# Transformer layer with conditioned normalization, grouped-query attention and a GELU MLP

A Trainium2 kernel in raw Bass, and a series of changes to it. Each change is traced through the code, then its result is given.

The kernel runs an attention half and then an MLP half over eight sequences of 512 tokens, with one instruction program per engine and explicit semaphores between them. In the attention half a front stage splits and multiplies the weights, normalizes the first inputs and builds the condition columns; then each sequence is worked through in beats over four key groups, four key tiles and four query heads. Keys and queries are split into high and low parts and stacked by DMA into `k_stack` and `q_stack`, whose rows `STACK:SHIFT` carry ones against the negated row maxima, so that one matmul gives shifted scores for `ACT.Exp`. TensorE fills the PSUM banks, ScalarE and VectorE empty them, GPSIMD adds probabilities and residuals, and the sync queue moves data. Hand-overs are counted semaphores, with most targets computed from the sequence, group and tile indices.

## The inputs

The reference program's inputs, by name, type and shape:

~~~text
x: float32 [8, 512, 512]
cond_1024: float32 [8, 512]
L0_cond_wq: float32 [512, 512]
L0_cond_wk: float32 [128, 512]
L0_cond_wv: float32 [128, 512]
L0_cond_wo: float32 [512, 512]
L0_cond_w1: float32 [2048, 512]
L0_cond_b1: float32 [2048]
L0_cond_w2: float32 [512, 2048]
L0_cond_b2: float32 [512]
L0_cond_wc: float32 [3072, 512]
L0_cond_bc: float32 [3072]
~~~

## The kernel

This version passes the check below. Parts that the changes do not touch are left out, as marked.

~~~python
import concourse.bass as bass
from concourse import mybir
from contextlib import ExitStack
P = 128
B, N, D = 8, 512, 512
HKV, R, HD = 4, 4, 32
DFF = 2048
TT = N // P
KD = D // P
NJ = DFF // P
RING = 3
WEIGHTS_AHEAD = 2
NC = 4 * KD
SH1, SC1, SH2, SC2 = (i * KD for i in range(4))
EPS = 1e-5
SCORE_SCALE = 1.0 / float(HD) ** 0.5
STACK = 3 * HD
SHIFT = STACK + 2
LOW_ROW = 32
SILU = LOW_ROW + B
BEATS = HKV * TT * R
FILL = {
# ... lines 23 to 39 left out
LAST_FILL = {
# ... lines 41 to 57 left out
GROUP = TT * R
PV_AT = {(1, 1): (-2, -1), (2, 3): (0, 1)}
PV_COPY = (1, 1)
SUM_AT = (1, 1)
LN_AT = (2, 0)
INVERT_AT = (2, 1)
REFINE_AT = (2, 2)
RECIP_AT = (2, 2)
DIVIDE_AT = (2, 3)
HIGH_AT = (3, 0)
LOW_AT = (3, 3)
TURN_BEAT = 10
TWO_ROWS = 6
ACT_LAG, DVE_LAG, COPY_LAG, TURN_LAG = 1, 2, 2, 3
STATS_AT = (40, 41, 43, 44)
MOMENTS_AT = 51
EPS_AT = 51
SHIFT_AT = 54
NORM_AT = (54, 55, 59, 63)
COND_AT = 2
RESID_AFTER = {0: (0,), 1: (1,), 2: (2, 3)}
TAKER = {"T": "dve", "V": "act", "K": "dve", "Q": "dve", "O": "dve"}
def parts_of(token):
    if token == "VT" or token[0] == "T":
        return token, range(1)
    name = token.rstrip("abcd")
    return name, ["abcd".index(c) for c in token[len(name):]]
# ... lines 85 to 90 left out
def ended(n, has_last, has_next):
    return [name for name, quarters in fill(n, has_last, has_next)
            if name == "VT" or name[0] == "T" or KD - 1 in quarters]
FRONT = """
# ... lines 95 to 101 left out
RAW, EARLY = 4, 22
class Units:
    def __init__(self, order, base):
        self.at = {name: i for i, name in enumerate(order)}
        self.order, self.base = order, base
    def bank(self, name):
        return self.at[name] % 2
    def ready(self, name):
        return self.base["all"] + (self.at[name] + 1)
    def taken(self, name):
        who = TAKER[name[0]]
        mine = [n for n in self.order if TAKER[n[0]] == who]
        return self.base[who] + (mine.index(name) + 1)
    def after(self):
        return {k: self.base[k] + n for k, n in sizes(self.order).items()}
def sizes(order):
    return {"all": len(order), "act": sum(TAKER[n[0]] == "act" for n in order),
            "dve": sum(TAKER[n[0]] == "dve" for n in order)}
def seq_order(has_last, has_next):
    return [name for n in range(BEATS) for name in ended(n, has_last, has_next)]
def before_units():
    return Units([n for t in FRONT if t[0] in "TKQV" for n, quarters in [parts_of(t)] if n[0] == "T" or KD - 1 in quarters],
                 {"all": 0, "act": 0, "dve": 0})
# ... lines 125 to 131 left out
def after_units():
    return Units(["O0", "O1", "O2", "O3"], seq_units(B - 1, True, False).after())
ROWS = R * TT
# ... lines 135 to 142 left out
ROW_ITEMS = row_items()
AHEAD = sum(1 for beat in ROW_ITEMS for ahead, _ in beat if ahead == 2)
def row_no(b, g, i):
    return b * (HKV * (ROWS + 1)) + (g * (ROWS + 1) + i)
def layer_kernel(nc, x, cond, wq, wk, wv, wo, w1, b1, w2, b2, wc, bc, out):
    f32, f32r = mybir.dt.float32, mybir.dt.float32r
    ALU, ACT, AX = mybir.AluOpType, mybir.ActivationFunctionType, mybir.AxisListType
    x1_dram = nc.dram_tensor("x1_scratch", (B, N, D), f32, kind="Internal").ap()
    gate_dram = nc.dram_tensor("gate_scratch", (B, 2, D), f32, kind="Internal").ap()
    def seq_dram(t, b):
        return t[bass.ds(b, 1), :, :].rearrange("a (t p) d -> p (a t) d", p=P)
    def as_f32(ap):
        return ap.bitcast(f32)
    with ExitStack() as ctx:
        def sb(stack, name, shape, dt=f32):
            return stack.enter_context(nc.sbuf_tensor(name, shape, dt))
        def ps(stack, name, shape, dt=f32):
            return stack.enter_context(nc.psum_tensor(name, shape, dt))
        def sem(name):
            return ctx.enter_context(nc.semaphore(name))
# ... lines 163 to 180 left out
        def load_weights(sp, j):
            sp.dma_start(as_f32(spare[j % RING][0][:, :]), w1[j * P:j * P + P, :]).then_inc(w_loaded[j % RING], 16)
            sp.dma_start(as_f32(spare[j % RING][1][:, :]).rearrange("p (o i) -> p o i", o=KD),
                         w2[:, j * P:j * P + P].rearrange("(o p) i -> p o i", p=P)).then_inc(w_loaded[j % RING], 16)
# ... lines 185 to 197 left out
        with nc.Block() as block:
            @block.sync
            def _(sp):
                first[0](sp)
                second[0](sp)
            @block.gpsimd
            def _(pool):
                first[1](pool)
                second[1](pool)
            @block.scalar
            def _(act):
                first[2](act, weights_high)
                second[2](act)
            @block.vector
            def _(dve):
                first[3](dve, weights_low)
                second[3](dve)
            @block.tensor
            def _(pe):
                first[4](pe, turn_weights)
                second[4](pe)
def attention(nc, f32, f32r, ALU, ACT, AX, sb, ps, sem, as_f32, seq_dram, ident, cond_cols, bias_cols, neg_half, norm_bufs,
              norm_sems, spare, resid, gate_now, gated, x1_stored, load_weights, wk_t, wv_t, x, cond, wq, wk, wv, wo,
              b1, wc, bc, x1_dram, gate_dram):
    xa, stats, mean_var, var_eps, rstd, shift_col, cond_now, h = norm_bufs
    x_loaded, stats_done, moments_done, eps_added, rstd_ready, shift_ready, normed = norm_sems
    with ExitStack() as st:
        k_part, q_part = spare[0], spare[1:]
        scaled_mean = sb(st, "scaled_mean", [P, TT])
        v_full = sb(st, "v_full", [P, N])
        v = sb(st, "v", [P, TT, P])
        k_stack = sb(st, "k_stack", [P, HKV, N], f32r)
        q_stack = sb(st, "q_stack", [P, HKV, R, N], f32r)
        neg_max = sb(st, "neg_max", [P, 2, ROWS])
        max_row = [sb(st, f"max_row{i}", [ROWS, P], f32r) for i in range(2)]
        probs = [sb(st, f"probs{i}", [P, R, N]) for i in range(TT)]
        probs_sum = sb(st, "probs_sum", [P, R, N])
        ones = sb(st, "ones", [P, HD])
        inverse = sb(st, "inverse", [P, N])
        attn_raw = sb(st, "attn_raw", [P, N])
        attn = [sb(st, f"attn{i}", [P, HKV + 1, N], f32r) for i in range(2)]
        key_bank = [ps(st, f"key_bank{i}", [P, N]) for i in range(2)]
        row_bank = [ps(st, f"row_bank{i}", [P, N]) for i in range(2)]
        proj_bank = [ps(st, f"proj_bank{i}", [P, N]) for i in range(2)]
        pv_bank = ps(st, "pv_bank", [P, N])
        sum_bank = ps(st, "sum_bank", [P, N])
        silu_both = sb(st, "silu_both", [P, KD, SILU], f32r)
        b1_rows = sb(st, "b1_rows", [NJ, P])
        wq_t = [sb(st, f"wq_t{i}", [P, KD, D], f32r) for i in range(2)]
        wo_t = [sb(st, f"wo_t{i}", [P, KD, D], f32r) for i in range(2)]
        c_row = silu_row = v_full[0:B, :]
        raw = {"c0": probs[0][:, :, :], "c1": probs[1][:, :, :], "q": probs[2][:, :, :], "c2": probs[3][:, :, :],
               "o": probs[0][:, :, :], "c3": probs_sum[:, :, :], "c4": resid[:, :, :], "c5": probs[1][:, :, :],
               "k": as_f32(spare[2][0][:, :]).rearrange("p (o d) -> p o d", o=1),
               "v": as_f32(spare[2][1][:, :]).rearrange("p (o d) -> p o d", o=1)}
        wc_t = [[q_stack[:, 3, 0, :], q_stack[:, 3, 3, :]], [q_stack[:, 3, 1, :], q_stack[:, 2, 2, :]],
                [q_stack[:, 3, 2, :], q_stack[:, 2, 3, :]]]
        cond_rows = [t[0:B, :] for t in (gate_now[:, :], v[:, :, :].rearrange("p t n -> p (t n)"), gated[0][:, :], inverse[:, :],
                                      attn_raw[:, :], gated[1][:, :])]
        w_dst = {"q": wq_t, "k": wk_t, "v": wv_t, "o": wo_t}
        weights = [t[1:].split(".") for t in FRONT if t[0] == "W"]
        weights = [(which, int(kt)) for which, kt in weights]
        products = [u for u, (which, _) in enumerate(weights) if which[0] == "c"]
        TURNED = [0, 1, 3, 4]
        row_ready, row_taken = sem("row_ready"), sem("row_taken")
        consts_ready = sem("consts_ready")
        cond_copied = sem("cond_copied")
        modulated, h_hi, k_hi, q_hi = sem("modulated"), sem("h_hi"), sem("k_hi"), sem("q_hi")
        k_stacked = [sem(f"k_stacked{g}") for g in range(HKV)]
        q_stacked = [[sem(f"q_stacked{i}{r}") for r in range(R)] for i in range(2)]
        max_hi, max_stacked = sem("max_hi"), sem("max_stacked")
        keys_scored, exp_done, pv_done, pv_copied = sem("keys_scored"), sem("exp_done"), sem("pv_done"), sem("pv_copied")
        added, sums_ready, log_done, inverse_ready = sem("added"), sem("sums_ready"), sem("log_done"), sem("inverse_ready")
        sums_taken, refined_done, attn_scaled = sem("sums_taken"), sem("refined_done"), sem("attn_scaled")
        attn_hi, attn_split = sem("attn_hi"), sem("attn_split")
        mean_scaled = sem("mean_scaled")
        gate_loaded, resid_loaded, x1_added = sem("gate_loaded"), sem("resid_loaded"), sem("x1_added")
        w_banks = key_bank + row_bank
        cond_bank, small_bank = sum_bank, pv_bank
        SILU_AT, B1_AT = len(TURNED) * KD * B, len(TURNED) * KD * B + KD * B
        proj_ready = sem("proj_ready")
        proj_taken = {"act": sem("proj_taken_act"), "dve": sem("proj_taken_dve")}
        ident_zero, ident_ready, half_ready = sem("ident_zero"), sem("ident_ready"), sem("half_ready")
        c_loaded, b1_loaded = sem("c_loaded"), sem("b1_loaded")
        bias_loaded = [sem(f"bias_loaded{i}") for i in range(6)]
        raw_loaded = {n: sem(f"raw_loaded_{n}") for n in raw}
        silu_zero, silu_done, silu_turned, silu_hi, silu_split = (sem("silu_zero"), sem("silu_done"), sem("silu_turned"),
# ... lines 285 to 289 left out
        def w_bank(u):
            return w_banks[u % RAW if u < EARLY else u % 2]
        def w_back(u):
            return max([p for p in range(u) if w_bank(p) is w_bank(u)], default=None)
        def w_of(token):
            which, kt = token[1:].split(".")
            return weights.index((which, int(kt)))
# ... lines 297 to 303 left out
        STACKED = 3 * 16
        def group_no(b, g):
            return b * HKV + g
        def attn_at(i, b, g):
            if b == B - 1:
                return wq_t[i][:, g, :]
            return attn[i][:, HKV if b % 2 == 1 and g == 0 else g, :]
        def gpsimd_last(g, u):
            sums = [(g * GROUP + (kt + 1) * R, "sum", kt) for kt in range(1, adds_in(B - 1) + 1)]
            ends = [(n + 2, "resid", int(name[1])) for n in range(BEATS) for name in ended(n, True, False) if name[0] == "O"]
            return sorted(sums + [e for e in ends if e[0] // GROUP == g or (g == HKV - 1 and e[0] >= BEATS)])
        def adds_in(b):
            return TT - 2 if b == B - 1 else TT - 1
        def adds_no(b, g):
            return b * HKV * (TT - 1) + g * adds_in(b)
        def after_bank(tt):
            return None if tt < 2 else row_bank[tt - 2]
        def tile_no(b, g, kt):
            return b * (HKV * TT) + (g * TT + kt)
        def exps_no(b, g, kt):
            return b * (HKV * TT * R) + (g * TT + kt) * R
        def queries_stacked(b, g):
            return b * (HKV // 2 * STACKED) + (g // 2 + 1) * STACKED
        def rowed(b, g, has_next):
            if g < HKV:
                return b, g
            return (b + 1, g - HKV) if has_next else None
        def rows_in(b, n, has_next):
            g, beat = divmod(n, GROUP)
            found = [(rowed(b, g + ahead, has_next), i) for ahead, i in ROW_ITEMS[beat]]
            return [(*to, i) for to, i in found if to]
# ... lines 335 to 341 left out
        def store_x1(sp, b):
            sp.wait_ge(x1_added, b * TT + TT)
            sp.dma_start(seq_dram(x1_dram, b), resid[:, :, :]).then_inc(x1_stored, 16)
        def on_sync(sp):
            def load_x(src, b):
                sp.dma_start(xa[:, :, :], seq_dram(src, b)).then_inc(x_loaded, 16)
            def load_resid(b):
                if b > 0:
# ... lines 350 to 353 left out
            def stack_k(g):
                for row, part in ((0, 0), (1, 0), (2, 1)):
                    sp.dma_start(as_f32(k_stack[HD * row:HD * row + HD, g, :]),
                                 as_f32(k_part[part][HD * g:HD * g + HD, :])).then_inc(k_stacked[g], 16)
            def stack_q(u, g):
                sp.wait_ge(proj_taken["dve"], u.taken(f"Q{g}"))
                for r in range(R):
                    for row, part in ((0, 0), (1, 1), (2, 0)):
                        sp.dma_start(as_f32(q_stack[HD * row:HD * row + HD, g, r, :]),
                                     as_f32(q_part[g % 2][part][HD * r:HD * r + HD, :])).then_inc(q_stacked[g % 2][r], 16)
            def stack_max(b, g):
                sp.wait_ge(row_taken, row_no(b, g, ROWS) + 1)
                for part in range(2):
                    row = as_f32(q_stack[STACK + part:STACK + part + 1, g, :, :])
                    sp.dma_start(row.rearrange("o r n -> o (r n)"), as_f32(max_row[part][:, :])).then_inc(max_stacked, 16)
            def load_raw(name, w):
                sp.dma_start(raw[name], w.rearrange("(o p) i -> p o i", p=P)).then_inc(raw_loaded[name], 16)
            def load_part(i):
                load_raw(f"c{i}", wc[D * i:D * i + D, :])
            def load_bias(i):
                sp.dma_start(cond_rows[i], bc[D * i:D * i + D].rearrange("(a d) -> a d", a=1).partition_broadcast(B)
                             .rearrange("p a d -> p (a d)")).then_inc(bias_loaded[i], 16)
# ... lines 376 to 412 left out
            def sequence(b, has_last, has_next, is_second_last=False):
                u = seq_units(b, has_last, has_next)
                if has_last:
                    sp.wait_ge(keys_scored, exps_no(b, 0, 0))
                stack_k(3)
                stack_q(seq_units(b - 1, b > 1, True) if has_last else before_units(), 2)
                stack_max(b, 1)
                sp.wait_ge(keys_scored, exps_no(b, 1, 0))
                stack_q(u, 3)
                if has_last:
# ... lines 423 to 432 left out
                if has_next:
                    sp.wait_ge(keys_scored, exps_no(b, 2, 0))
                    stack_k(1)
                    stack_q(u, 0)
                stack_max(b, 3)
                if has_next:
                    sp.wait_ge(keys_scored, exps_no(b, 3, 0))
                    stack_k(2)
                    stack_q(u, 1)
# ... lines 442 to 459 left out
        def on_gpsimd(pool):
            def rstd_of(b):
                pool.wait_ge(eps_added, b + 1)
                nc.gpsimd.tensor_tensor(rstd[:, :], var_eps[:, :], neg_half[:, :], ALU.pow).then_inc(rstd_ready, 1)
                pool.wait_ge(rstd_ready, b + 1)
                nc.gpsimd.tensor_tensor(scaled_mean[:, :], mean_var[:, :, 0], rstd[:, :], ALU.mult).then_inc(mean_scaled, 1)
            def add_probs(b, g, kt):
                pool.wait_ge(exp_done, exps_no(b, g, kt) + R)
                if kt > 1:
                    pool.wait_ge(added, adds_no(b, g) + (kt - 1))
                first_in = probs[0] if kt == 1 else probs_sum
                nc.gpsimd.tensor_tensor(probs_sum[:, :, :], first_in[:, :, :], probs[kt][:, :, :],
                                        ALU.add).then_inc(added, 1)
            def add_resid(b, tt, u):
                if tt == 0:
                    pool.wait_ge(resid_loaded, b * 16 + 16)
                pool.wait_ge(proj_taken["dve"], u.taken(f"O{tt}"))
                nc.gpsimd.tensor_tensor(resid[:, tt, :], resid[:, tt, :], gated[tt % 2][:, :],
                                        ALU.add).then_inc(x1_added, 1)
            def before():
                nc.gpsimd.memset(ident[:, :], 0.0).then_inc(ident_zero, 1)
                pool.wait_ge(ident_zero, 1)
                nc.gpsimd.affine_select(out=ident[:, :], in_=ident[:, :], compare_op=ALU.not_equal, fill=1.0,
                                        base=0, pattern=[[-1, P]], channel_multiplier=1).then_inc(ident_ready, 1)
                nc.gpsimd.memset(as_f32(silu_both[:, :, :]), 0.0).then_inc(silu_zero, 1)
                nc.gpsimd.memset(neg_half[:, :], -0.5).then_inc(half_ready, 1)
                pool.wait_ge(half_ready, 1)
                nc.gpsimd.memset(as_f32(k_stack[STACK:SHIFT, :, :]), 1.0).then_inc(consts_ready, 1)
                pool.wait_ge(consts_ready, 1)
                nc.gpsimd.memset(ones[:, :], 1.0).then_inc(consts_ready, 1)
                rstd_of(0)
                rstd_of(1)
            def sequence(b, has_last, has_next):
                u = seq_units(b, has_last, has_next)
                for g in range(HKV):
                    if has_last or g > 0:
                        pool.wait_ge(sums_ready, group_no(b, g))
                    if not has_next:
                        for _, what, i in gpsimd_last(g, u):
                            if what == "resid":
                                add_resid(b - 1, i, u)
                            elif g < HKV - 1:
                                add_probs(b, g, i)
                        continue
                    for kt in range(1, adds_in(b) + 1):
                        add_probs(b, g, kt)
                    if g == HKV - 2:
                        rstd_of(b + 2)
                    if has_last:
                        for tt in RESID_AFTER.get(g, ()):
                            add_resid(b - 1, tt, u)
            def after(b):
                for tt in range(TT):
                    add_resid(b, tt, after_units())
            sequences(pool, before, sequence, after)
        def on_scalar(act, weights_high):
            def copy_cond(b):
# ... lines 517 to 522 left out
            def add_eps(b):
                act.wait_ge(moments_done, b * TT + TT)
                nc.scalar.activation(var_eps[:, :], mean_var[:, :, 1], ACT.Copy, bias=EPS).then_inc(eps_added, 1)
            def shift_of(b):
                act.wait_ge(mean_scaled, b + 1)
                nc.scalar.activation(shift_col[:, :], scaled_mean[:, :], ACT.Copy, scale=-1.0).then_inc(shift_ready, 1)
            def norm(b, tt):
                if tt == 0:
                    act.wait_ge(shift_ready, b + 1)
                nc.scalar.activation(xa[:, tt, :], xa[:, tt, :], ACT.Identity, scale=rstd[:, tt:tt + 1],
                                     bias=shift_col[:, tt:tt + 1]).then_inc(normed, 1)
# ... lines 534 to 541 left out
            def h_high(b, u, kt):
                act.wait_ge(modulated, b * KD + (kt + 1))
                nc.scalar.activation(h[0][:, kt, :], proj_bank[u.bank(f"T{kt}")][:, :], ACT.Copy).then_inc(h_hi, 1)
            def k_high(b, u, is_first=False):
                act.wait_ge(proj_ready, u.ready("K"))
                if not is_first:
                    act.wait_ge(k_stacked[HKV - 1], b * STACKED)
                nc.scalar.activation(k_part[0][:, :], proj_bank[u.bank("K")][:, :], ACT.Copy).then_inc(k_hi, 1)
# ... lines 550 to 556 left out
            def take_v(u):
                act.wait_ge(proj_ready, u.ready("V"))
                nc.scalar.activation(v_full[:, :], proj_bank[u.bank("V")][:, :], ACT.Copy).then_inc(proj_taken["act"], 1)
# ... lines 560 to 571 left out
            def exp(b, g, kt, r, has_last):
                if r == 0 and (has_last or g > 0):
# ... lines 574 to 577 left out
                    else:
                        act.wait_ge(sums_ready, group_no(b, g))
                act.wait_ge(keys_scored, exps_no(b, g, kt) + (r + 1))
                nc.scalar.activation(probs[kt][:, r, :], key_bank[r % 2][:, :], ACT.Exp).then_inc(exp_done, 1)
            def copy_pv(b, g, is_first=False):
                act.wait_ge(pv_done, tile_no(b, g, TT - 1) + 1)
                if not is_first:
                    act.wait_ge(attn_scaled, group_no(b, g))
                nc.scalar.activation(attn_raw[:, :], pv_bank[:, :], ACT.Copy).then_inc(pv_copied, 1)
            def log_sums(b, g, is_first=False):
                n = group_no(b, g)
                act.wait_ge(sums_ready, n + 1)
                if not is_first:
                    act.wait_ge(refined_done, n)
                nc.scalar.activation(inverse[:, :], sum_bank[:, :], ACT.Ln).then_inc(log_done, 1)
            def invert(b, g):
                act.wait_ge(log_done, group_no(b, g) + 1)
                nc.scalar.activation(inverse[:, :], inverse[:, :], ACT.Exp, scale=-1.0).then_inc(inverse_ready, 1)
            def attn_high(b, g):
                act.wait_ge(attn_scaled, group_no(b, g) + 1)
                nc.scalar.activation(attn_at(0, b, g), sum_bank[:, :], ACT.Copy).then_inc(attn_hi, 1)
# ... lines 599 to 682 left out
            def sequence(b, has_last, has_next):
                u = seq_units(b, has_last, has_next)
                for n in range(BEATS):
                    beat(b, n, u, has_last, has_next)
# ... lines 687 to 694 left out
        def on_vector(dve, weights_low):
            def tile_stats(b, tt):
                if tt == 0:
                    dve.wait_ge(x_loaded, b * 16 + 16)
                nc.vector.bn_stats(stats[:, tt, :], xa[:, tt, :]).then_inc(stats_done, 1)
            def moments(b):
                for tt in range(TT):
                    nc.vector.bn_aggr(mean_var[:, tt, :], stats[:, tt, :]).then_inc(moments_done, 1)
            def h_low(b, kt, u):
                dve.wait_ge(h_hi, b * KD + (kt + 1))
                nc.vector.tensor_tensor(h[1][:, kt, :], proj_bank[u.bank(f"T{kt}")][:, :], as_f32(h[0][:, kt, :]),
                                        ALU.subtract).then_inc(proj_taken["dve"], 1)
            def k_low(b, u):
                dve.wait_ge(k_hi, b + 1)
                nc.vector.tensor_tensor(k_part[1][:, :], proj_bank[u.bank("K")][:, :], as_f32(k_part[0][:, :]),
                                        ALU.subtract).then_inc(proj_taken["dve"], 1)
            def q_low(b, g, u):
                dve.wait_ge(q_hi, group_no(b, g) + 1)
                nc.vector.scalar_tensor_tensor(out=q_part[g % 2][1][:, :], in0=proj_bank[u.bank(f"Q{g}")][:, :],
                                               scalar=SCORE_SCALE, in1=as_f32(q_part[g % 2][0][:, :]),
                                               op0=ALU.mult, op1=ALU.subtract).then_inc(proj_taken["dve"], 1)
            def row_max(b, g, i):
                dve.wait_ge(row_ready, row_no(b, g, i) + 1)
                nc.vector.tensor_reduce(out=neg_max[:, g % 2, i:i + 1], in_=row_bank[(g + i) % 2][:, :], op=ALU.max,
                                        axis=AX.X, negate=True).then_inc(row_taken, 1)
            def max_low(b, g):
                dve.wait_ge(max_hi, group_no(b, g) + 1)
                nc.vector.tensor_tensor(max_row[1][:, :], row_bank[g % 2][0:ROWS, 0:P],
                                        as_f32(max_row[0][:, :]), ALU.subtract).then_inc(row_taken, 1)
            def refine(b, g):
                dve.wait_ge(inverse_ready, group_no(b, g) + 1)
                nc.vector.tensor_tensor(sum_bank[:, :], sum_bank[:, :], inverse[:, :], ALU.mult).then_inc(sums_taken, 1)
            def reciprocal(b, g):
                dve.wait_ge(sums_taken, group_no(b, g) + 1)
                nc.vector.scalar_tensor_tensor(out=sum_bank[:, :], in0=sum_bank[:, :], scalar=2.0, in1=inverse[:, :],
                                               op0=ALU.subtract, op1=ALU.mult).then_inc(refined_done, 1)
            def divide(b, g):
                n = group_no(b, g) + 1
                dve.wait_ge(refined_done, n)
                dve.wait_ge(pv_copied, n)
                nc.vector.scalar_tensor_tensor(out=sum_bank[:, :], in0=attn_raw[:, :], scalar=-1.0, in1=sum_bank[:, :],
                                               op0=ALU.mult, op1=ALU.mult).then_inc(attn_scaled, 1)
            def add_probs(b, g, kt):
                if kt == 1:
# ... lines 739 to 745 left out
            def attn_low(b, g):
                dve.wait_ge(attn_hi, group_no(b, g) + 1)
                nc.vector.tensor_tensor(attn_at(1, b, g), sum_bank[:, :], as_f32(attn_at(0, b, g)),
                                        ALU.subtract).then_inc(attn_split, 1)
            def gate(b, tt, u, bank=None):
# ... lines 751 to 755 left out
                nc.vector.tensor_tensor(gated[tt % 2][:, :], (bank or proj_bank[u.bank(f"O{tt}")])[:, :], gate_now[:, :],
                                        ALU.mult).then_inc(proj_taken["dve"], 1)
            def silu_low():
                dve.wait_ge(silu_hi, 1)
                nc.vector.tensor_tensor(silu_both[:, :, LOW_ROW:SILU], small_bank[:, SILU_AT:SILU_AT + KD * B]
                                        .rearrange("p (k b) -> p k b", k=KD), as_f32(silu_both[:, :, 0:B]),
                                        ALU.subtract).then_inc(silu_split, 1)
            def weight_low(token):
                u = w_of(token)
                dve.wait_ge(w_hi, u + 1)
                nc.vector.tensor_tensor(unit_dst(u, 1), w_bank(u)[:, :], as_f32(unit_dst(u, 0)), ALU.subtract).then_inc(w_split, 1)
            def add_bias(i):
                dve.wait_ge(multiplied, i * KD + KD)
# ... lines 769 to 772 left out
            def take_columns(i):
                n = TURNED.index(i)
                dve.wait_ge(cols_turned, n + 1)
                nc.vector.tensor_scalar(cond_cols[:, :, n * KD:n * KD + KD],
                                        small_bank[:, n * KD * B:(n + 1) * KD * B].rearrange("p (k b) -> p b k", k=KD),
                                        1.0 if i in (1, 4) else 0.0, None, ALU.add).then_inc(cols_taken, 1)
            def before():
                u = before_units()
                for token in FRONT:
                    name = token if token[0] in "WMBXNSrstCb" else parts_of(token)[0]
                    ends = token[0] in "KQV" and KD - 1 in parts_of(token)[1]
                    if token == "S":
                        silu_low()
                    elif token[0] == "W":
                        weight_low(token)
                    elif token[0] == "B":
                        add_bias(int(token[1]))
                    elif token[0] == "C":
                        take_columns(int(token[1]))
                    elif token[0] == "X":
                        b = int(token[1])
                        for tt in range(TT):
                            tile_stats(b, tt)
                        dve.wait_ge(stats_done, b * TT + TT)
                        moments(b)
                    elif token[0] == "r":
                        row_max(0, 0, int(token[1:]))
                    elif token == "b1":
                        dve.wait_ge(b1_turned, 1)
                        nc.vector.tensor_copy(bias_cols[:, :], small_bank[:, B1_AT:B1_AT + NJ]).then_inc(b1_taken, 1)
                    elif token == "t":
                        max_low(0, 0)
                    elif token[0] == "s":
                        if int(token[1:]) < AHEAD:
                            row_max(0, 1, int(token[1:]))
                    elif token[0] == "T":
                        h_low(0, int(token[1]), u)
                    elif ends and name == "K":
                        k_low(0, u)
                    elif ends and name[0] == "Q":
                        q_low(0, int(name[1]), u)
            def beat(b, n, u, has_last, has_next):
                g, (kt, r) = n // GROUP, divmod(n % GROUP, R)
# ... lines 816 to 848 left out
            def sequence(b, has_last, has_next):
                u = seq_units(b, has_last, has_next)
                for n in range(BEATS):
                    beat(b, n, u, has_last, has_next)
# ... lines 853 to 863 left out
        def on_tensor(pe, turn_weights):
# ... lines 865 to 903 left out
            def project_v(u, tiles):
                if 0 in tiles:
                    room(u, "V")
                part_product(proj_bank[u.bank("V")][:, :], lambda i, kt: wv_t[i][:, kt, :], lambda j, kt: h[j][:, kt, :], tiles)
# ... lines 908 to 911 left out
                    pe.wait_ge(attn_split, b * HKV + (max(groups) + 1))
                part_product((bank or proj_bank[u.bank(f"O{tt}")])[:, :], lambda i, g: attn_at(i, b, g)[:, tt * P:tt * P + P],
                             lambda j, g: wo_t[j][:, g, :], groups)
            def rows(b, g, i):
                if i == 0:
                    pe.wait_ge(k_stacked[g], b * STACKED + STACKED)
                if i % TT == 0:
                    pe.wait_ge(q_stacked[g % 2][i // TT], queries_stacked(b, g))
                if not (isinstance(b, int) and b == 0 and g == 0 and i < 2):
                    pe.wait_ge(row_taken, row_no(b, g, i) - 1)
                r, qt = i // TT, i % TT
                nc.tensor.matmul(row_bank[(g + i) % 2][:, :], q_stack[0:STACK, g, r, qt * P:qt * P + P],
                                 k_stack[0:STACK, g, :], start=True, stop=True).then_inc(row_ready, 1)
            def turn_max(b, g):
                pe.wait_ge(row_taken, row_no(b, g, ROWS))
                nc.tensor.transpose(row_bank[g % 2][0:ROWS, 0:P], neg_max[:, g % 2, :], ident[:, :]).then_inc(row_ready, 1)
            def scores(b, g, kt, r, has_last):
                if kt == 0 and r == 0:
                    pe.wait_ge(max_stacked, group_no(b, g) * 32 + 32)
                if has_last or g > 0 or kt > 0 or r >= 2:
                    pe.wait_ge(exp_done, exps_no(b, g, kt) + (r - 1))
                nc.tensor.matmul(key_bank[r % 2][:, :], k_stack[0:SHIFT, g, kt * P:kt * P + P],
                                 q_stack[0:SHIFT, g, r, :], start=True, stop=True).then_inc(keys_scored, 1)
            def values(b, g, kt, is_first=False):
                pe.wait_ge(exp_done, exps_no(b, g, kt) + R)
                if kt == 0 and not is_first:
                    pe.wait_ge(pv_copied, group_no(b, g))
                for r in range(R):
                    last = nc.tensor.matmul(pv_bank[HD * r:HD * r + HD, :], v[:, kt, g * HD:g * HD + HD],
                                            probs[kt][:, r, :], start=(kt == 0), stop=(kt == TT - 1))
                last.then_inc(pv_done, 1)
            def sums(b, g, is_first=False):
                pe.wait_ge(added, adds_no(b, g) + adds_in(b))
                if not is_first:
                    pe.wait_ge(attn_split, group_no(b, g))
                summed = [probs_sum] + ([probs[TT - 1]] if adds_in(b) < TT - 1 else [])
                if len(summed) > 1:
                    pe.wait_ge(exp_done, exps_no(b, g, TT - 1) + R)
                for i, tile in enumerate(summed):
                    for r in range(R):
                        last = nc.tensor.matmul(sum_bank[HD * r:HD * r + HD, :], ones[:, :], tile[:, r, :],
                                                start=(i == 0), stop=(i == len(summed) - 1))
                last.then_inc(sums_ready, 1)
            def turn_silu():
                pe.wait_ge(ident_ready, 1)
                pe.wait_ge(silu_done, 1)
                for kt in range(KD):
                    last = nc.tensor.transpose(small_bank[:, SILU_AT + kt * B:SILU_AT + kt * B + B],
                                               silu_row[:, kt * P:kt * P + P], ident[0:B, 0:B])
                last.then_inc(silu_turned, 1)
# ... lines 962 to 995 left out
            def before():
                u = before_units()
                for token in FRONT:
# ... lines 999 to 1006 left out
                    elif token[0] == "r":
                        if token == "r0":
                            pe.wait_ge(consts_ready, 2)
                            pe.wait_ge(w_split, EARLY)
                        rows(0, 0, int(token[1:]))
# ... lines 1012 to 1068 left out
            def sequence(b, has_last, has_next):
                u = seq_units(b, has_last, has_next)
                for n in range(BEATS):
                    beat(b, n, u, has_last, has_next)
# ... lines 1073 to 1087 left out
def mlp(nc, f32, f32r, ALU, ACT, sb, ps, sem, as_f32, seq_dram, ident, cond_cols, bias_cols, neg_half, norm_bufs,
        spare, resid, gate_now, gated, store_x1, x1_stored, banks_taken, banks_count, w_loaded, load_weights, b2, x1_dram, gate_dram, out):
    xb, stats, mean_var, var_eps, rstd, shift_col, cond_now, h = norm_bufs
    with ExitStack() as st:
# ... lines 1092 to 1100 left out
        POOL_TILES = 2
# ... lines 1102 to 1110 left out
        def sequences(eng, body):
            body(0, True, True)
            with eng.Fori(1, B - 1) as b:
                body(b, False, True)
            body(B - 1, False, False)
        def turn_bank(j, half):
            return acc[half] if j < WEIGHTS_AHEAD else turn[half]
# ... lines 1118 to 1123 left out
        def weights_low(dve, j):
            dve.wait_ge(w_hi, 2 * j + 1)
            nc.vector.tensor_tensor(w1_t[1][:, :, j * P:j * P + P], turn_bank(j, 0)[:, :].rearrange("p (k n) -> p k n", k=KD),
                                    as_f32(w1_t[0][:, :, j * P:j * P + P]), ALU.subtract).then_inc(w_split, 1)
            dve.wait_ge(w_hi, 2 * j + 2)
            nc.vector.tensor_tensor(w2_t[1][:, j, :], turn_bank(j, 1)[:, :], as_f32(w2_t[0][:, j, :]),
# ... lines 1130 to 1142 left out
        def on_sync(sp):
# ... lines 1144 to 1161 left out
            def load_ring(j):
                sp.wait_ge(w_turned, 2 * (j - RING) + 2)
                load_weights(sp, j)
            def load_next(b, is_first):
                if not is_first:
                    sp.wait_ge(turned, b * KD)
                sp.dma_start(xb[:, :, :], seq_dram(x1_dram, b + 1)).then_inc(x_loaded, 16)
            def store(b):
                sp.wait_ge(y_added, b * TT + TT)
                sp.dma_start(seq_dram(out, b), y[:, :, :]).then_inc(out_stored, 16)
                sp.wait_ge(out_stored, b * 16 + 16)
# ... lines 1173 to 1178 left out
            sequences(sp, body)
        def on_gpsimd(pool):
            def next_rstd(b):
                pool.wait_ge(eps_added, b + 1)
                nc.gpsimd.tensor_tensor(rstd[:, :], var_eps[:, :], neg_half[:, :], ALU.pow).then_inc(rstd_ready, 1)
            def bias_resid(b, is_first):
                if is_first:
                    pool.wait_ge(b2_loaded, 16)
                else:
                    pool.wait_ge(resid_biased, b * TT)
                pool.wait_ge(gate_loaded, b * 16 + 16)
                nc.gpsimd.tensor_tensor(gated_b2[:, :], b2_rows[:, :], gate_now[:, :], ALU.mult).then_inc(b2_gated, 1)
                pool.wait_ge(b2_gated, b + 1)
                pool.wait_ge(resid_loaded, b * 16 + 16)
                for tt in range(TT):
                    nc.gpsimd.tensor_tensor(resid[:, tt, :], resid[:, tt, :], gated_b2[:, :], ALU.add).then_inc(resid_biased, 1)
            def body(b, is_first, has_next):
                if has_next:
                    next_rstd(b)
                bias_resid(b, is_first)
                for tt in range(TT if has_next else POOL_TILES):
                    n = b * TT + (tt + 1)
                    pool.wait_ge(acc_taken, n)
                    pool.wait_ge(resid_biased, n)
                    nc.gpsimd.tensor_tensor(y[:, tt, :], y[:, tt, :], resid[:, tt, :], ALU.add).then_inc(y_added, 1)
            sequences(pool, body)
        def on_scalar(act):
# ... lines 1206 to 1222 left out
            def gelu(b, j):
                act.wait_ge(up_ready, b * NJ + (j + 1))
                nc.scalar.activation(up[j % 2][:, :], up[j % 2][:, :], ACT.Gelu,
                                     bias=bias_cols[:, j:j + 1]).then_inc(gelu_done, 1)
# ... lines 1227 to 1252 left out
        def on_vector(dve):
            def next_tile_stats(b):
                nc.vector.tensor_copy(cond_now[:, :], cond_cols[:, bass.ds(b + 1, 1), :].rearrange("p a j -> p (a j)")).then_inc(cond_copied, 1)
                dve.wait_ge(x_loaded, b * 16 + 16)
                for tt in range(TT):
                    nc.vector.bn_stats(stats[:, tt, :], xb[:, tt, :]).then_inc(stats_done, 1)
            def next_moments(b):
                for tt in range(TT):
                    nc.vector.bn_aggr(mean_var[:, tt, :], stats[:, tt, :]).then_inc(moments_done, 1)
                dve.wait_ge(moments_done, b * TT + TT)
                nc.vector.tensor_scalar(var_eps[:, :], mean_var[:, :, 1], EPS, None, ALU.add).then_inc(eps_added, 1)
            def next_shift(b):
                dve.wait_ge(rstd_ready, b + 1)
                nc.vector.scalar_tensor_tensor(out=shift_col[:, :], in0=mean_var[:, :, 0], scalar=-1.0,
                                               in1=rstd[:, :], op0=ALU.mult, op1=ALU.mult).then_inc(shift_ready, 1)
            def h_low(b, kt):
                dve.wait_ge(h_hi, b * KD + (kt + 1))
                nc.vector.tensor_tensor(h[1][:, kt, :], turn[kt % 2][:, :], as_f32(h[0][:, kt, :]),
                                        ALU.subtract).then_inc(h_split, 1)
            def hidden_low(b, j):
                dve.wait_ge(hid_hi, b * NJ + (j + 1))
                nc.vector.tensor_tensor(hidden[j % 2][1][:, :], up[j % 2][:, :], as_f32(hidden[j % 2][0][:, :]),
                                        ALU.subtract).then_inc(hid_split, 1)
            def take_acc(b, is_first):
# ... lines 1277 to 1279 left out
                for tt in range(TT):
                    dve.wait_ge(acc_ready, b * TT + (tt + 1))
                    nc.vector.tensor_tensor(y[:, tt, :], acc[tt][:, :], gate_now[:, :], ALU.mult).then_inc(acc_taken, 1)
            def add_last(b, tt):
                dve.wait_ge(acc_taken, b * TT + (tt + 1))
                dve.wait_ge(resid_biased, b * TT + (tt + 1))
                nc.vector.tensor_tensor(y[:, tt, :], y[:, tt, :], resid[:, tt, :], ALU.add).then_inc(y_added_last, 1)
# ... lines 1287 to 1310 left out
        def on_tensor(pe):
            PASSES = ((0, 0), (0, 1), (1, 0))
# ... lines 1313 to 1365 left out
_INS = ["x", "cond_1024", "L0_cond_wq", "L0_cond_wk", "L0_cond_wv", "L0_cond_wo", "L0_cond_w1", "L0_cond_b1",
        "L0_cond_w2", "L0_cond_b2", "L0_cond_wc", "L0_cond_bc"]
def kernel(**inputs):
# ... lines 1369 to 1374 left out
    for name in _INS:
        a = _np.ascontiguousarray(inputs[name])
        arrays[f"in_{name}_dram"] = a
        args.append(nc.dram_tensor(f"in_{name}_dram", a.shape, _mybir.dt.from_np(a.dtype), kind="ExternalInput").ap())
    out = nc.dram_tensor("out_0_dram", (B, N, D), _mybir.dt.float32, kind="ExternalOutput").ap()
# ... lines 1380 to 1383 left out
~~~

## The check

Each version is built for the chip and then run in the instruction-level simulator with its race detector on. The run must end, and the outputs must be finite and agree with the reference within bounds. A version can fail by a data race (a PSUM bank conflict among them), a semaphore race, a deadlock, NaN or inf, wrong values, a read of memory that it has not written, or a refusal by the build. The simulator fills memory that was never written with NaN and refuses most reads of bytes that still belong to an earlier tile.

## Change 1, to the kernel above

~~~diff
--- before.py
+++ after.py
@@ -224,6 +224,7 @@
     with ExitStack() as st:
         k_part, q_part = spare[0], spare[1:]
         scaled_mean = sb(st, "scaled_mean", [P, TT])
+        tmp_dot = sb(st, "tmp_dot", [P, N])
         v_full = sb(st, "v_full", [P, N])
         v = sb(st, "v", [P, TT, P])
         k_stack = sb(st, "k_stack", [P, HKV, N], f32r)
@@ -260,7 +261,7 @@
         products = [u for u, (which, _) in enumerate(weights) if which[0] == "c"]
         TURNED = [0, 1, 3, 4]
         row_ready, row_taken = sem("row_ready"), sem("row_taken")
-        consts_ready = sem("consts_ready")
+        rest_zero, consts_ready, dotted = sem("rest_zero"), sem("consts_ready"), sem("dotted")
         cond_copied = sem("cond_copied")
         modulated, h_hi, k_hi, q_hi = sem("modulated"), sem("h_hi"), sem("k_hi"), sem("q_hi")
         k_stacked = [sem(f"k_stacked{g}") for g in range(HKV)]
@@ -484,6 +485,10 @@
                 nc.gpsimd.memset(as_f32(silu_both[:, :, :]), 0.0).then_inc(silu_zero, 1)
                 nc.gpsimd.memset(neg_half[:, :], -0.5).then_inc(half_ready, 1)
                 pool.wait_ge(half_ready, 1)
+                nc.gpsimd.memset(as_f32(k_stack[STACK:P, :, :]), 0.0).then_inc(rest_zero, 1)
+                nc.gpsimd.memset(as_f32(q_stack[STACK:P, 0:2, :, :]), 0.0).then_inc(rest_zero, 1)
+                nc.gpsimd.memset(as_f32(q_stack[STACK:P, 2, 0:2, :]), 0.0).then_inc(rest_zero, 1)
+                pool.wait_ge(rest_zero, 3)
                 nc.gpsimd.memset(as_f32(k_stack[STACK:SHIFT, :, :]), 1.0).then_inc(consts_ready, 1)
                 pool.wait_ge(consts_ready, 1)
                 nc.gpsimd.memset(ones[:, :], 1.0).then_inc(consts_ready, 1)
@@ -791,6 +796,9 @@
                         take_columns(int(token[1]))
                     elif token[0] == "X":
                         b = int(token[1])
+                        dve.wait_ge(x_loaded, b * 16 + 16)
+                        nc.vector.scalar_tensor_tensor(out=tmp_dot[:, :], in0=xa[:, 0, :], scalar=1.0, in1=xa[:, 1, :], op0=ALU.mult, op1=ALU.mult, accum_out=stats[:, 0, 0:1]).then_inc(dotted, 1)
+                        dve.wait_ge(dotted, b + 1)
                         for tt in range(TT):
                             tile_stats(b, tt)
                         dve.wait_ge(stats_done, b * TT + TT)
@@ -930,8 +938,8 @@
                     pe.wait_ge(max_stacked, group_no(b, g) * 32 + 32)
                 if has_last or g > 0 or kt > 0 or r >= 2:
                     pe.wait_ge(exp_done, exps_no(b, g, kt) + (r - 1))
-                nc.tensor.matmul(key_bank[r % 2][:, :], k_stack[0:SHIFT, g, kt * P:kt * P + P],
-                                 q_stack[0:SHIFT, g, r, :], start=True, stop=True).then_inc(keys_scored, 1)
+                nc.tensor.matmul(key_bank[r % 2][:, :], k_stack[:, g, kt * P:kt * P + P],
+                                 q_stack[:, g, r, :], start=True, stop=True).then_inc(keys_scored, 1)
             def values(b, g, kt, is_first=False):
                 pe.wait_ge(exp_done, exps_no(b, g, kt) + R)
                 if kt == 0 and not is_first:
~~~

The change zeroes rows `STACK:P` of `k_stack` and part of `q_stack`, widens the `scores` matmul to all partitions, and adds a product of two `xa` tiles into `tmp_dot` at each `X` token. Two things are to be checked: whether every row of `k_stack` and `q_stack` that `scores` reads is written and contributes correctly, and whether `dotted` orders the `accum_out` write before `tile_stats` rewrites `stats`.

`STACK` is 96 and `SHIFT` is 98. `stack_k` fills rows 0 to 95 of `k_stack`. GPSIMD zeroes rows 96 to 127, passes `pool.wait_ge(rest_zero, 3)`, one count per zeroing memset, and only then writes ones to rows 96 and 97, so rows 98 to 127 stay zero. In `q_stack` the memsets zero those rows in ten of sixteen (g, r) slots. The other six are the full-partition `wc_t` tiles, which hold finite weights, so each added product is zero. `pe.wait_ge(consts_ready, 2)` at `r0` covers the memsets. `scores` of group 2 waits for `max_stacked` at 96, which needs row maxima that VectorE takes only after `before`, where it issues `weight_low`.

Each product raises `dotted` by one. `rstd_of(0)` and `rstd_of(1)` in GPSIMD's `before` require `X0` and `X1`. They wait for 1 and 2, each reached only by that token's own product. The first `bn_stats` is issued after that wait, so it overwrites a word of `stats` that has already landed.

Verdict: it passes the check.

Result: the version passed the check.

## Change 2, on top of change 1

~~~diff
--- before.py
+++ after.py
@@ -797,8 +797,8 @@
                     elif token[0] == "X":
                         b = int(token[1])
                         dve.wait_ge(x_loaded, b * 16 + 16)
-                        nc.vector.scalar_tensor_tensor(out=tmp_dot[:, :], in0=xa[:, 0, :], scalar=1.0, in1=xa[:, 1, :], op0=ALU.mult, op1=ALU.mult, accum_out=stats[:, 0, 0:1]).then_inc(dotted, 1)
-                        dve.wait_ge(dotted, b + 1)
+                        nc.vector.scalar_tensor_tensor(out=inverse[:, :], in0=xa[:, 0, :], scalar=1.0, in1=xa[:, 1, :], op0=ALU.mult, op1=ALU.mult, accum_out=stats[:, 0, 0:1]).then_inc(dotted, 1)
+                        dve.wait_ge(dotted, 1)
                         for tt in range(TT):
                             tile_stats(b, tt)
                         dve.wait_ge(stats_done, b * TT + TT)
~~~

The change sends the product at each `X` token to `inverse` instead of `tmp_dot` and makes the following wait on `dotted` a constant 1. Two things are to be checked: whether the write of `inverse` is ordered against the `load_bias` and `add_bias` use of `cond_rows[3]`, and whether `dotted` at 1 orders each `accum_out` write before `bn_stats` writes `stats`.

`cond_rows[3]` is `inverse[0:B, :]`, and `load_bias(3)` has a DMA from the sync queue write those 8 rows, raising `bias_loaded[3]` by 16. The product now writes `inverse[:, :]`, all 128 rows, on VectorE. The one wait ahead of it in the `X` branch is `dve.wait_ge(x_loaded, b * 16 + 16)`, and `load_x` raises that semaphore for `xa`. The Trainium skill, page "DMA: Bandwidth & Descriptors", gives a DMA's own completion semaphore as the ordering an author has. At `X0` the two writes of rows 0 to 7 are therefore unordered. If the DMA lands first, the product replaces the bias held for `add_bias(3)`.

`dotted` rises once per `X` token. At `X0` the wait for 1 is met by that token's own product. At `X1` the count is already 1, so the wait passes at once and the write of `stats[:, 0, 0:1]` is unordered against `bn_stats`. That second fault needs the second token; the unguarded write of `inverse` is met at the first.

Verdict: it fails with a data race.

Result: the version failed with a data race.

~~~text
RaceCondition: Single-core race (core 0)
WRITE(inverse) without proper synchronization with prior op WRITE(inverse) that updates bias_loaded3 to 16, but this WRITE only waited on bias_loaded3 >= 0. The prior op is SDMA packets on HWDGE queue of SP (qSPDynamicHW) engines 0,1,2,3,4,5,6,7 (#13 on engine 0).
Prior Instruction I-66 :  SP DMACopy out=[dt.float32@inverse_set:[[512, 8], [1, 512]]] in=[dt.float32@in_L0_cond_bc_dram_set+1536:[[0, 8], [1, 512]]] queue=qSPDynamicHW mode=Copy oob_is_err=True cce_op=AluOpType.bypass single_packet=False ant_dge_precooked=True  update:S[bias_loaded3]+=16
[cut]
~~~

## Change 3, on top of change 1

~~~diff
--- before.py
+++ after.py
@@ -798,7 +798,7 @@
                         b = int(token[1])
                         dve.wait_ge(x_loaded, b * 16 + 16)
                         nc.vector.scalar_tensor_tensor(out=tmp_dot[:, :], in0=xa[:, 0, :], scalar=1.0, in1=xa[:, 1, :], op0=ALU.mult, op1=ALU.mult, accum_out=stats[:, 0, 0:1]).then_inc(dotted, 1)
-                        dve.wait_ge(dotted, b + 1)
+                        dve.wait_ge(dotted, 1)
                         for tt in range(TT):
                             tile_stats(b, tt)
                         dve.wait_ge(stats_done, b * TT + TT)
~~~

The change replaces the wait on `dotted` for `b + 1` after the product at each `X` token with a wait for 1. Two things are to be checked: whether `dotted` at 1 orders every `accum_out` write to `stats[:, 0, 0:1]` before the `bn_stats` that rewrites it, and whether the product's read of `xa` ends before `norm` overwrites those tiles.

`dotted` gets one increment per `X` token, from the product. GPSIMD's `before` calls `rstd_of(0)` and `rstd_of(1)`, so both `X0` and `X1` run in the front. At `X0` the count goes from 0 to 1 and the wait for 1 holds until that product ends. At `X1` the count is already 1, so `dve.wait_ge(dotted, 1)` passes before the second product has completed. That product writes `stats[:, 0, 0:1]` through `accum_out`, and the next `bn_stats` writes `stats[:, 0, :]`, the same word. The Trainium skill, page "VectorE: DVE Perf Modes", says that the drain between VectorE operations is no fence for data. Two writes to one word therefore stand unordered, and a late sum would enter the moments of tile 0.

The read of `xa` is safe. `norm` waits for `shift_ready`, which follows `mean_scaled`, `rstd_ready`, `eps_added` and `moments_done`. `bn_aggr` waits for `stats_done` of `bn_stats` instructions queued behind the product, so its input has been streamed by then. The fault is in `stats`, at the second token.

Verdict: it fails with a data race.

Result: the version failed with a data race.

~~~text
RaceCondition: Single-core race (core 0)
WRITE(stats) without proper synchronization with prior op WRITE(stats) which is DVE instruction #85, but this WRITE is only synchronized with DVE instructions through #79.
Prior Instruction I-4260 : DVE TensorScalarPtr wait:S[x_loaded]>=32 out=[dt.float32@tmp_dot_set:[[512, 128], [1, 512]], dt.float32@stats_set:[[24, 128], [1, 1]]] in=[dt.float32@xa_set:[[2048, 128], [1, 512]], 1, dt.float32@xa_set+512:[[2048, 128], [1, 512]]] op0=AluOpType.mult reverse0=False op1=AluOpType.mult reverse1=False apply_transpose=False is_tensor_scalar_addr=False is_scalar_tensor_tensor=True is_tensor_tensor_scan=False negate_second_output=False  update:S[dotted]++1
[cut]
~~~

## Change 4, to the kernel above

This one passes the check and is taken as given; a later change starts from it.

~~~diff
--- before.py
+++ after.py
@@ -260,7 +260,7 @@
         products = [u for u, (which, _) in enumerate(weights) if which[0] == "c"]
         TURNED = [0, 1, 3, 4]
         row_ready, row_taken = sem("row_ready"), sem("row_taken")
-        consts_ready = sem("consts_ready")
+        rest_zero, consts_ready = sem("rest_zero"), sem("consts_ready")
         cond_copied = sem("cond_copied")
         modulated, h_hi, k_hi, q_hi = sem("modulated"), sem("h_hi"), sem("k_hi"), sem("q_hi")
         k_stacked = [sem(f"k_stacked{g}") for g in range(HKV)]
~~~

## Change 5, on top of change 1

~~~diff
--- before.py
+++ after.py
@@ -938,8 +938,8 @@
                     pe.wait_ge(max_stacked, group_no(b, g) * 32 + 32)
                 if has_last or g > 0 or kt > 0 or r >= 2:
                     pe.wait_ge(exp_done, exps_no(b, g, kt) + (r - 1))
-                nc.tensor.matmul(key_bank[r % 2][:, :], k_stack[:, g, kt * P:kt * P + P],
-                                 q_stack[:, g, r, :], start=True, stop=True).then_inc(keys_scored, 1)
+                nc.tensor.matmul(key_bank[r % 2][:, :], k_stack[0:SHIFT, g, kt * P:kt * P + P],
+                                 q_stack[0:SHIFT, g, r, :], start=True, stop=True).then_inc(keys_scored, 1)
             def values(b, g, kt, is_first=False):
                 pe.wait_ge(exp_done, exps_no(b, g, kt) + R)
                 if kt == 0 and not is_first:
~~~

The change narrows the `scores` operands back to rows `0:SHIFT` and keeps the zeroing memsets and the product at each `X` token. Two things are to be checked: whether the zeroing of `k_stack` and `q_stack` from row `STACK` ends before the ones and the `stack_max` rows land there, and whether `dotted` orders the `accum_out` write before `tile_stats` writes `stats`.

GPSIMD issues three zeroing memsets, each raising `rest_zero` by one, and stops at `pool.wait_ge(rest_zero, 3)`. All three have ended before ones go to `k_stack[STACK:SHIFT, :, :]`, rows 96 and 97. Then `consts_ready` reaches 1 and, after `ones`, 2. The PE waits for `consts_ready` at 2 before `rows(0, 0, 0)`. That matmul raises `row_ready`, `row_max` follows and raises `row_taken`, and `stack_max` for group 0 needs `row_taken` at `row_no(0, 0, 16) + 1`, which is 17. The maxima thus reach rows 96 and 97 of `q_stack` well behind the zeros. `scores` reads `0:SHIFT`, so the zeros in rows 98 to 127 are not read at all.

The product raises `dotted` once at `X0` and once at `X1`. The waits are for `b + 1`, so 1 and then 2, and neither can pass before that token's own product has completed. `bn_stats` on tile 0 is issued behind the wait and rewrites the word the product left in `stats[:, 0, 0:1]`. The statistics come from `bn_stats` alone.

Verdict: it passes the check.

Result: the version passed the check.

## Change 6, on top of change 4

~~~diff
--- before.py
+++ after.py
@@ -484,6 +484,10 @@
                 nc.gpsimd.memset(as_f32(silu_both[:, :, :]), 0.0).then_inc(silu_zero, 1)
                 nc.gpsimd.memset(neg_half[:, :], -0.5).then_inc(half_ready, 1)
                 pool.wait_ge(half_ready, 1)
+                nc.gpsimd.memset(as_f32(k_stack[STACK:P, :, :]), 0.0).then_inc(rest_zero, 1)
+                nc.gpsimd.memset(as_f32(q_stack[STACK:P, 0:2, :, :]), 0.0).then_inc(rest_zero, 1)
+                nc.gpsimd.memset(as_f32(q_stack[STACK:P, 2, 0:2, :]), 0.0).then_inc(rest_zero, 1)
+                pool.wait_ge(rest_zero, 3)
                 nc.gpsimd.memset(as_f32(k_stack[STACK:SHIFT, :, :]), 1.0).then_inc(consts_ready, 1)
                 pool.wait_ge(consts_ready, 1)
                 nc.gpsimd.memset(ones[:, :], 1.0).then_inc(consts_ready, 1)
~~~

The change zeroes rows `STACK:P` of `k_stack` and of part of `q_stack`, and waits for `rest_zero` at 3 before the memset of ones. Two things are to be checked: whether all writes of zero to `k_stack[STACK:SHIFT]` end before its ones are written, and whether the `q_stack` memsets stay clear of `wc_t` and precede the `stack_max` writes.

Rows 96 and 97 of `k_stack` are written twice on GPSIMD, first with 0.0 as part of `STACK:P` and then with 1.0 as `STACK:SHIFT`. The Trainium skill, page "GPSIMD Engine Reference", says that consecutive Pool instructions are no barrier between its cores; here an explicit wait settles the order in any case. Each of the three zeroing memsets adds 1 to `rest_zero`, and `pool.wait_ge(rest_zero, 3)` stands before the memset of ones. Three increments meet a wait of three, so the ones are the last value.

The `q_stack` memsets cover groups 0 and 1 with every r, and group 2 with r 0 and 1. `wc_t` uses group 3 with r 0 to 3 and group 2 with r 2 and 3, so no slot is shared. `stack_max` for group 0 waits for `row_taken` at 17. Those counts follow `rows`, which on the PE stands behind `pe.wait_ge(consts_ready, 2)`, and `consts_ready` rises only after `rest_zero` is 3. `stack_q` writes rows 0 to 95, outside the zeroed range.

Verdict: it passes the check.

Result: the version passed the check.
